# A change to a kernel

A Trainium2 kernel in raw Bass. Each change is traced through the code before it is run; then its result is given, and at the end why.

## The inputs

From the reference program:

~~~python
kernel_name = 'mk_lm_tower_d1_tok_ids256_r4_a9478b'
~~~

The reference program's inputs, by name, type and shape:

~~~text
x: int32 [128, 128]
L0_tok_emb_table: float32 [25001, 64]
L0_tok_geo_table: float32 [25001, 64]
L0_tok_visit_table: float32 [25001, 24]
L0_tok_w_item: float32 [64, 64]
L0_tok_b_item: float32 [64]
L0_tok_w_geo: float32 [64, 64]
L0_tok_b_geo: float32 [64]
L0_tok_w_visit: float32 [24, 64]
L0_tok_b_visit: float32 [64]
L0_tok_w_fuse: float32 [192, 64]
L0_tok_b_fuse: float32 [64]
L0_tok_ln_gamma: float32 [64]
L0_tok_ln_beta: float32 [64]
L0_attn_Wq: float32 [64, 64]
L0_attn_bq: float32 [64]
L0_attn_Wk: float32 [64, 64]
L0_attn_bk: float32 [64]
L0_attn_Wv: float32 [64, 64]
L0_attn_bv: float32 [64]
L0_attn_Wo: float32 [64, 64]
L0_attn_bo: float32 [64]
L0_ffn_attention_mask: float32 [8, 1, 1, 1024]
L0_ffn_wr: float32 [64, 1]
L0_ffn_br: float32 [1]
L0_ffn_w1: float32 [64, 256]
L0_ffn_b1: float32 [256]
L0_ffn_w2: float32 [256, 64]
L0_ffn_b2: float32 [64]
~~~

## The kernel

This version passes the check below. Parts that the changes do not touch are left out, as marked.

~~~python
from contextlib import ExitStack
import concourse.bass as bass
from concourse import mybir
F32 = mybir.dt.float32
F32R = mybir.dt.float32r
BF16 = mybir.dt.bfloat16
I32 = mybir.dt.int32
ALU = mybir.AluOpType
ACT = mybir.ActivationFunctionType
AX = mybir.AxisListType.X
P = 128
D = 64
VD = 24
FEAT = 2 * D + VD
HEADS = 4
HD = D // HEADS
HID = 4 * D
GB = 4
NG = P // GB
GT = GB * P
KEEP = P // 2 - 1
LN_EPS = 1e-5
SCALE = HD ** -0.5
# ... lines 24 to 26 left out
PARTS = ((0, TAIL), (TAIL, P))
DVE_SUMS = ((0, 16), (16, 8), (24, 16), (40, 8), (48, 8), (56, 8), (TAIL, 8), (P - GB, GB))
POOL_SUMS = ((64, 8), (72, 8), (80, 8), (88, 8), (96, 8), (104, 8), (TAIL + 8, 4))
ACT_SCALES = (2, 5)
# ... lines 31 to 37 stand in the diff
    ("b_ig", 1), ("b_vi", 1), ("b_fu", 1), ("b_q", 1), ("b_k", 1), ("b_1", 2), ("lo_row", 1),
]
COL, _at = {}, 0
for _n, _c in _COLS:
# ... lines 42 to 48 stand in the diff
            return ctx.enter_context(nc.sbuf_tensor(name, shape, dt))
        def sem(name):
# ... lines 51 to 61 stand in the diff
        ident_bf = sb("ident_bf", [P, P], BF16)
        ones_r = sb("ones_r", [P, P], F32R)
        g_tenth = sb("g_tenth", [P, D])
        b_tenth = sb("b_tenth", [P, D])
        bq_lo = sb("bq_lo", [P, 1])
# ... lines 67 to 69 left out
        R = sb("R", [P, P, D])
        Y = sb("Y", [P, P, D])
        W = sb("W", [P, P])
        idx = [sb(f"idx{p}", [P, GB], I32) for p in range(2)]
        G = [sb(f"G{p}", [P, GB, FEAT]) for p in range(2)]
        gv = sb("gv", [P, GB, VD])
        ig_in = sb("ig_in", [P, GT])
        vi_in = sb("vi_in", [P, P])
        cat = sb("cat", [P, GT])
# ... lines 79 to 82 left out
        rs1, rs2, rs3 = (sb(f"rs{n}", [P, GB]) for n in (1, 2, 3))
        minus_half = sb("minus_half", [P, GB])
        t1 = sb("t1", [P, GB, D])
# ... lines 86 to 93 stand in the diff
        k_pair = [sb(f"k_pair{p}", [P, 2, GT], F32R) for p in range(2)]
        k_bd = sb("k_bd", [P, GB, HEADS, P], F32R)
        k_hi = [sb(f"k_hi{p}", [P, GT], F32R) for p in range(2)]
        k_lo = [sb(f"k_lo{p}", [P, GT], F32R) for p in range(2)]
        V = [sb(f"V{p}", [P, GB, HEADS, HD + 1]) for p in range(2)]
        neg_max = sb("neg_max", [P, P])
        max_t = sb("max_t", [GB * HEADS, P], F32R)
        max_row = sb("max_row", [P, GB, HEADS * P], F32R)
        prob = sb("prob", [P, GB, HEADS, P])
        rsum = sb("rsum", [P, GB, HEADS])
# ... lines 104 to 111 stand in the diff
        left = sb("left", [P, P])
        top = sb("top", [P, 8])
        over = sb("over", [P, P])
        equal = sb("equal", [P, P])
        order = sb("order", [P, P])
# ... lines 117 to 123 stand in the diff
        zeros_ready = sem("zeros_ready")
        bd_zeros_ready = sem("bd_zeros_ready")
        ids_ready = sem("ids_ready")
# ... lines 127 to 129 left out
        S = {n: sem(n) for n in (
            "idx_ready", "gv_ready", "gt_ready", "vt_ready", "gt_out", "vt_out", "ig_ready",
            "vi_ready",
# ... lines 133 to 144 stand in the diff
            sem(n) for n in ("wT_ready", "vector_step", "coefT_ready", "cT_ready", "coef_ready"))
        scaled, summed, pool_scaled, pool_summed = (
            sem(n) for n in ("scaled", "summed", "pool_scaled", "pool_summed"))
# ... lines 148 to 150 left out
        def wait(eng, name, per, g, k=None, alone=False):
            k = per if k is None else k
            if type(g) is int:
                if g < 0:
                    return
                if g >= NG:
                    g, k = NG - 1, per
            eng.wait_ge(S[name], g * per + k)
            if alone and type(g) is not int:
                eng.sem_inc(passed, 1)
        def ends(eng, name, per, g, k=None, alone=False):
            if type(g) is int:
                wait(eng, name, per, g, k, alone)
        def on(g):
            return type(g) is not int or 0 <= g < NG
        def of(tile, g):
            return tile[:, bass.ds(g * GB, GB)]
        def pipeline(eng, step, ahead=2):
# ... lines 169 to 172 left out
                for odd in range(2):
                    step(t * 2 + (FIRST + odd), odd, t + FIRST // 2)
            for i in range(FIRST + 2 * turns, NG + 2):
# ... lines 176 to 183 stand in the diff
        @block.sync
        def _(sp):
            sp.dma_start(ids_sb[:, :], ids).then_inc(ids_in, 16)
            sp.dma_start(wt[:, :], packed).then_inc(consts_in, 16)
            sp.wait_ge(zeros_ready, 4)
            sp.wait_ge(bd_zeros_ready, 1)
            def step(i, odd, half):
                b, c = i + 1, i
                if on(c):
                    wait(sp, "max_t_ready", 1, c)
                    wait(sp, "st_ready", GB, c - 1)
                    sp.dma_start(max_row[0:1, :, :].rearrange("p b (h q) -> p (b h) q", h=HEADS
                                                              ).bitcast(F32),
                                 max_t[:, :].bitcast(F32)).then_inc(S["max_row_in"], 16)
                if on(b):
                    wait(sp, "kh_ready", 1, b)
                    wait(sp, "s_ready", GB, b - 1)
                    for h in range(HEADS):
                        rows = slice(32 * h, 32 * h + 32)
                        sp.dma_start(k_bd[rows, :, h, :].bitcast(F32),
                                     k_hi[1 - odd][rows, :].rearrange("p (b k) -> p b k", b=GB
                                                                      ).bitcast(F32)
                                     ).then_inc(S["k_bd_in"], 16)
                    wait(sp, "st_ready", GB, b - 2)
                    for pair in range(2):
                        rows = slice(64 * pair, 64 * pair + 64)
# ... lines 210 to 212 left out
                    wait(sp, "qs_ready", 1, b)
                    for h in range(HEADS):
                        rows = slice(32 * h, 32 * h + 32)
# ... lines 216 to 221 left out
                    wait(sp, "kl_ready", 1, b)
                    for pair in range(2):
                        rows = slice(64 * pair, 64 * pair + 64)
# ... lines 225 to 228 left out
            def store(first, count):
                sp.dma_start(out[first:first + count, :, :].rearrange("b t d -> t b d"),
                             R[:, first:first + count, :]).then_inc(stored, 16)
# ... lines 232 to 243 left out
        def _(pool):
            def fetch(g, par):
                pool.tensor_copy(idx[par][:, :], of(idx_all, g)).then_inc(S["idx_ready"], 1)
                wait(pool, "idx_ready", 1, g, alone=True)
                wait(pool, "gt_ready", 1, g - 2, alone=True)
                wait(pool, "gv_ready", 1, g - 2, alone=True)
                wait(pool, "u_ready", 1, g - 2, alone=True)
# ... lines 251 to 255 left out
            def rstd(mv, rs, src, dst, g):
                wait(pool, src, 1, g, alone=True)
                pool.tensor_scalar(rs[:, :], mv[:, :, 1], LN_EPS, None, ALU.add
                                   ).then_inc(S[dst], 1)
                wait(pool, dst, 2, g, 1, alone=True)
                pool.tensor_tensor(rs[:, :], rs[:, :], minus_half[:, :], ALU.pow
                                   ).then_inc(S[dst], 1)
            def visit(g, par, g_half):
                pool.wait_ge(gathered[par], g_half * 64 + 64)
                wait(pool, "vt_ready", 1, g - 1, alone=True)
# ... lines 266 to 273 left out
            for p in range(2):
                last = pool.memset(V[p][:, :, :, HD:HD + 1], 1.0)
            last.then_inc(zeros_ready, 1)
# ... lines 277 to 279 left out
            def add_routed(n):
                first, count = POOL_SUMS[n]
                part = slice(first, first + count)
# ... lines 283 to 288 left out
            def step(i, odd, half):
# ... lines 290 to 294 left out
                if on(d):
                    wait(pool, "x3_ready", 1, d, alone=True)
                    wait(pool, "w_ready", 1, d - 1, alone=True)
                    pool.tensor_tensor(xw[:, :, :], x3[:, :, :],
                                       w["wr"].unsqueeze(1).to_broadcast([P, GB, D]), ALU.mult
                                       ).then_inc(S["xw_ready"], 1)
                    pool.tensor_tensor(of(R, d), of(R, d), x3[:, :, :], ALU.add
                                       ).then_inc(S["r_ready"], 1)
                if on(a):
                    wait(pool, "h1_ready", 1, a - 1, alone=True)
# ... lines 305 to 308 left out
                    wait(pool, "u0_ready", 1, a, alone=True)
# ... lines 310 to 313 left out
                if on(a):
                    rstd(mv1, rs1, "mv1_ready", "rs1_ready", a)
                    wait(pool, "rs1_ready", 2, a, alone=True)
# ... lines 317 to 320 left out
                if type(i) is int and i >= NG - 1:
                    pool.wait_ge(coef_ready, 1)
                    wait(pool, "y_ready", 1, TAIL // GB - 1)
                    last = len(POOL_SUMS) - 1
# ... lines 325 to 331 left out
        def _(act):
            def scale_routed(n):
                act.wait_ge(coef_ready, 1)
                wait(act, "y_ready", 1, TAIL // GB - 1)
                first, count = DVE_SUMS[n]
                for q in range(first, first + count):
                    last = act.activation(Y[:, q, :], Y[:, q, :], ACT.Copy, scale=coef[:, q:q + 1])
                last.then_inc(act_scaled, 1)
# ... lines 340 to 346 left out
            def step(i, odd, half):
                a, b, c, e, d = i + 2, i + 1, i, i - 1, i - 2
                if on(a):
                    wait(act, "gt_ready", 1, a)
                    act.activation(ig_in[:, :], bank[4][:, :], ACT.Copy).then_inc(S["gt_out"], 1)
                    wait(act, "vt_ready", 1, a)
                    act.activation(vi_in[0:GB * VD, :], bank[5][0:GB * VD, 0:P], ACT.Copy
                                   ).then_inc(S["vt_out"], 1)
                    wait(act, "ig_ready", 1, a)
                    act.activation(cat[:, :], bank[6][:, :], ACT.Gelu, bias=w["b_ig"]
                                   ).then_inc(S["cat_ready"], 1)
                    wait(act, "vi_ready", 1, a)
                    act.activation(catv[:, :], bank[7][:, 0:2 * P], ACT.Gelu, bias=w["b_vi"]
                                   ).then_inc(S["catv_ready"], 1)
                if on(a):
                    wait(act, "fu_ready", 1, a)
                    ends(act, "ft_ready", 1, a - 1)
                    act.activation(fused[:, :], bank[6][:, 0:2 * P], ACT.Gelu, bias=w["b_fu"]
                                   ).then_inc(S["fused_ready"], 1)
# ... lines 366 to 403 stand in the diff
                        wait(act, "st_ready", GB, c, s + 1)
                        act.activation(prob[:, s, :, :].rearrange("p h q -> p (h q)"),
                                       bank[s][:, :], ACT.Exp, scale=SCALE
                                       ).then_inc(S["prob_ready"], 1)
                    if s == 0 and on(e) and not late(i):
# ... lines 409 to 411 left out
        def _(dve):
            dve.wait_ge(ids_in, 16)
            dve.tensor_scalar(idx_all[:, :], ids_sb[:, :], 0, 25000, ALU.max, ALU.min
                              ).then_inc(ids_ready, 1)
            dve.tensor_scalar(valid[:, :], ids_sb[:, :], 0, None, ALU.not_equal
# ... lines 417 to 433 stand in the diff
            dve.tensor_copy(wo_part[:, 1, :], wo_rest[:, 0, :]).then_inc(vector_step, 1)
            dve.wait_ge(vector_step, 3)
            dve.tensor_tensor(wo_rest[:, 1, :], wo_rest[:, 0, :], wo_part[:, 1, :], ALU.subtract
# ... lines 437 to 439 left out
            for tile in q_bd:
                dve.memset(tile[:, :, :, :, :].bitcast(F32), 0.0)
            dve.memset(k_bd[:, :, :, :].bitcast(F32), 0.0).then_inc(bd_zeros_ready, 1)
# ... lines 443 to 445 left out
            def stats(src, st, done, g):
                for b in range(GB):
                    last = dve.bn_stats(st[:, b, :], src(b))
                last.then_inc(S[done], 1)
            def moments(st, mv, st_done, mv_done, g):
                wait(dve, st_done, 1, g, alone=True)
                for b in range(GB):
                    last = dve.bn_aggr(mv[:, b, :], st[:, b, :])
                last.then_inc(S[mv_done], 1)
            def normalize(dst, src, mv, rs, done, g):
                for b in range(GB):
# ... lines 457 to 468 stand in the diff
            n = [setup_steps]
            def done(ins):
# ... lines 471 to 473 left out
            def take_weights(part):
                rows = slice(0, PARTS[part][1] - PARTS[part][0])
                dve.wait_ge(wT_ready, part + 1)
                done(dve.tensor_scalar(wt_rank[rows, :], bank[4 * (1 - part)][rows, 0:P],
                                       w["br"][rows, :], None, ALU.add))
            def rounds(part, r0, r1):
                rows = slice(0, PARTS[part][1] - PARTS[part][0])
                for r in range(r0, r1):
                    src = left if r else wt_rank
                    done(dve.max(top[rows, :], src[rows, :]))
                    done(dve.match_replace(left[rows, :], top[rows, :], src[rows, :], LOWEST))
            def select(part):
                rows = slice(0, PARTS[part][1] - PARTS[part][0])
                done(dve.max(top[rows, :], left[rows, :]))
# ... lines 488 to 500 left out
            def take_coef(part):
                dve.wait_ge(cT_ready, part + 1)
                first, end = PARTS[part]
                dve.tensor_copy(coef[:, first:end], bank[4][:, 0:end - first]
                                ).then_inc(coef_ready, 1)
                dve.wait_ge(coef_ready, part + 1)
            def add_routed(n):
                first, count = DVE_SUMS[n]
                part = slice(first, first + count)
                if n in ACT_SCALES:
                    dve.wait_ge(act_scaled, ACT_SCALES.index(n) + 1)
                else:
                    dve.tensor_tensor(Y[:, part, :], Y[:, part, :],
                                      coef[:, part].unsqueeze(2).to_broadcast([P, count, D]),
                                      ALU.mult).then_inc(scaled, 1)
                    dve.wait_ge(scaled, n + 1 - sum(m < n for m in ACT_SCALES))
                dve.tensor_tensor(R[:, part, :], R[:, part, :], Y[:, part, :], ALU.add
                                  ).then_inc(summed, 1)
# ... lines 519 to 525 stand in the diff
                for s in seqs:
                    wait(dve, "s_ready", GB, c, s + 1)
                    dve.tensor_reduce(neg_max[:, HEADS * s:HEADS * s + HEADS],
                                      bank[s][:, :].rearrange("p (h k) -> p h k", h=HEADS),
                                      AX, ALU.max, negate=True).then_inc(S["max_ready"], 1)
            def step(i, odd, half):
                a, b, c, e, d = i + 2, i + 1, i, i - 1, i - 2
                if on(d):
                    wait(dve, "wo_ready", 1, d)
                    dve.tensor_tensor(of(R, d), of(R, d),
                                      wo_bank(d)[:, 0:GB * D].rearrange("p (b d) -> p b d", b=GB),
                                      ALU.add).then_inc(S["h2_ready"], 1)
                if on(b):
                    moments(st2, mv2, "st2_ready", "mv2_ready", b)
                if on(d):
                    wait(dve, "h2_ready", 1, d, alone=True)
                    stats(kept(d), st3, "st3_ready", d)
                if on(c):
                    maxima(c, (0,))
                if on(d):
                    moments(st3, mv3, "st3_ready", "mv3_ready", d)
                if on(c):
                    maxima(c, (1,))
                if type(i) is int and i == NG - 2:
# ... lines 550 to 560 stand in the diff
                    add_routed(1 if i == NG else 4)
# ... lines 562 to 572 stand in the diff
                    wait(dve, "pv_ready", 1, e)
                    dve.reciprocal(rsum[:, :, :], pv[:, :, :, HD]).then_inc(S["rsum_ready"], 1)
                    wait(dve, "rsum_ready", 1, e)
                    ends(dve, "ot_ready", 1, e - 1)
                    dve.tensor_tensor(
                        o[:, :, 0:D].rearrange("p b (h d) -> p b h d", h=HEADS), pv[:, :, :, 0:HD],
                        rsum[:, :, :].unsqueeze(3).to_broadcast([P, GB, HEADS, HD]), ALU.mult
                    ).then_inc(S["o_ready"], 1)
                if on(b):
                    wait(dve, "qm_ready", 1, b)
# ... lines 583 to 590 stand in the diff
                if on(b):
# ... lines 592 to 599 stand in the diff
                    wait(dve, "mv1_ready", 1, a)
                    for s in range(GB):
                        last = dve.scalar_tensor_tensor(t1[:, s, :], ft[:, s, :], mv1[:, s, 0:1],
                                                        g_tenth[:, :], ALU.subtract, ALU.mult)
                    last.then_inc(S["t1_ready"], 1)
# ... lines 605 to 624 stand in the diff
                    wait(dve, "rm1_ready", 1, a)
                    for s in range(GB):
                        last = dve.scalar_tensor_tensor(kept(a)(s), t1[:, s, :], rs1[:, s:s + 1],
                                                        u[:, s, :], ALU.mult, ALU.add)
                    last.then_inc(S["h1_ready"], 1)
                if on(a):
                    wait(dve, "h1_ready", 1, a, alone=True)
# ... lines 632 to 637 left out
                if type(i) is int and i == NG - 1:
                    take_coef(0)
                    wait(dve, "r_ready", 1, TAIL // GB - 1)
                    add_routed(0)
                if on(d) and not late(i):
# ... lines 643 to 653 left out
            wait(dve, "r_ready", 1, NG - 1)
# ... lines 655 to 659 left out
        def _(pe):
            pe.wait_ge(consts_ready, 1)
            pe.wait_ge(zeros_ready, 3)
            mm = nc.tensor.matmul
            def attention_t(e):
                ends(pe, "o_ready", 1, e)
                wait(pe, "t1_ready", 1, e + 3)
                for s in range(GB):
                    last = mm(bank[5][:, s * P // 2:(s + 1) * P // 2].bitcast(BF16),
                              o[:, s, :], ident_bf[:, :], start=True, stop=True,
                              is_transpose=True)
                last.then_inc(S["ot_ready"], 1)
            def project(e):
                wait(pe, "o_t_ready", 1, e)
                if late(e + 1):
                    ends(pe, "prob_ready", GB, e)
                else:
                    ends(pe, "hid_ready", 2, e - 1)
                for s in range(GB):
                    for n in range(3):
                        last = mm(wo_bank(e)[:, s * D:(s + 1) * D],
                                  o_t[0:D + 1, s * P:(s + 1) * P], wo_part[0:D + 1, n, :],
                                  start=(n == 0), stop=(n == 2))
                last.then_inc(S["wo_ready"], 1)
            def ffn_second(d):
# ... lines 685 to 692 stand in the diff
                first, end = PARTS[part]
                wait(pe, "w_ready", 1, end // GB - 1)
                wait(pe, "v_out", 1, NG - 2 + part)
                mm(bank[4 * (1 - part)][0:end - first, 0:P], W[:, first:end], ident,
                   start=True, stop=True, is_transpose=True).then_inc(wT_ready, 1)
            def coefficients(part):
                rows = slice(0, PARTS[part][1] - PARTS[part][0])
                pe.wait_ge(coefT_ready, part + 1)
                mm(bank[4][:, rows], coef_t[rows, :], ident[rows, rows],
                   start=True, stop=True, is_transpose=True).then_inc(cT_ready, 1)
            def values(e, odd, seqs):
                for s in seqs:
                    for h in range(HEADS):
                        at = (s * HEADS + h) * (HD + 1)
                        last = mm(bank[5][:, at:at + HD + 1], prob[:, s, h, :],
                                  V[1 - odd][:, s, h, :], start=True, stop=True)
# ... lines 709 to 720 stand in the diff
                a, b, c, e, d = i + 2, i + 1, i, i - 1, i - 2
                if type(i) is int and i == NG - 2:
# ... lines 723 to 725 left out
                if on(a):
                    pe.wait_ge(gathered[odd], (half + 1) * 64 + 64)
                    wait(pe, "v_out", 1, a - 2)
                    for s in range(GB):
                        last = mm(bank[4][:, s * P:(s + 1) * P], G[odd][:, s, 0:2 * D], ident,
                                  start=True, stop=True, is_transpose=True)
                    last.then_inc(S["gt_ready"], 1)
                if on(a):
                    wait(pe, "gv_ready", 1, a)
                    ends(pe, "t1_ready", 1, a - 1)
                    wait(pe, "o_t_ready", 1, a - 4)
                    mm(bank[5][0:GB * VD, 0:P], gv[:, :, :].rearrange("p b d -> p (b d)"), ident,
                       start=True, stop=True, is_transpose=True).then_inc(S["vt_ready"], 1)
                if on(c):
                    wait(pe, "k_bd_in", 64, c)
# ... lines 741 to 748 stand in the diff
                    wait(pe, "h2_ready", 1, a - 4)
                    mm(bank[6][:, :], w["w_ig"], ig_in[:, :], start=True, stop=True
                       ).then_inc(S["ig_ready"], 1)
                if on(e):
                    ends(pe, "prob_ready", GB, e)
                    ends(pe, "v_out", 1, e)
                    wait(pe, "vt_out", 1, e + 3)
                    values(e, odd, (0,))
                if on(a):
                    wait(pe, "vt_out", 1, a)
                    ends(pe, "y_ready", 1, a - 5)
                    for n in range(2):
                        last = mm(bank[7][:, n * P:(n + 1) * P],
                                  w["w_vi"][0:GB * VD, n * P:(n + 1) * P], vi_in[0:GB * VD, :],
                                  start=True, stop=True)
                    last.then_inc(S["vi_ready"], 1)
                if on(e):
                    values(e, odd, (1,))
                if on(a):
                    wait(pe, "catv_ready", 1, a)
                    mm(bank[6][:, 0:2 * P], w["w_fv"], catv[:, :], start=True, stop=False)
                    for n, wf in enumerate(("w_fe", "w_fo")):
                        last = mm(bank[6][:, 0:2 * P], w[wf],
                                  cat[:, :].rearrange("p (r s q) -> p s r q", r=2, s=2)[:, n],
# ... lines 773 to 783 stand in the diff
                    values(e, odd, (2,))
                if on(c):
                    wait(pe, "max_ready", GB, c)
                    mm(bank[0][:, 0:P], neg_max[:, :], ident, start=True, stop=True,
# ... lines 788 to 811 stand in the diff
                if type(i) is int and i == NG + 1:
                    ffn_second(NG - 2)
                if on(a):
                    wait(pe, "fused_ready", 1, a)
                    wait(pe, "o_ready", 1, a - 3)
                    for n in range(2):
                        last = mm(bank[5][:, n * P:(n + 1) * P], fused[:, n * P:(n + 1) * P],
                                  ident, start=True, stop=True, is_transpose=True)
                    last.then_inc(S["ft_ready"], 1)
                if on(d):
# ... lines 822 to 847 stand in the diff
                    scores_t(c, odd, (3,))
                if on(e) and not late(i):
                    attention_t(e)
                if on(d) and not late(i):
                    ffn_second(d)
                if on(e) and not late(i):
# ... lines 854 to 857 left out
def kernel(x, L0_tok_emb_table, L0_tok_geo_table, L0_tok_visit_table, L0_tok_w_item,
           L0_tok_b_item, L0_tok_w_geo, L0_tok_b_geo, L0_tok_w_visit, L0_tok_b_visit,
           L0_tok_w_fuse, L0_tok_b_fuse, L0_tok_ln_gamma, L0_tok_ln_beta, L0_attn_Wq, L0_attn_bq,
           L0_attn_Wk, L0_attn_bk, L0_attn_Wv, L0_attn_bv, L0_attn_Wo, L0_attn_bo,
           L0_ffn_attention_mask, L0_ffn_wr, L0_ffn_br, L0_ffn_w1, L0_ffn_b1, L0_ffn_w2,
           L0_ffn_b2):
    import numpy as np
    import concourse.bacc as bacc
    from concourse.bass_utils import run_bass_kernel_spmd
    c = {n: np.zeros((P, b - a), np.float32) for n, (a, b) in COL.items()}
    def per_head(wt):
        wt = wt.reshape(wt.shape[0], HEADS, 1, HD)
# ... lines 870 to 876 stand in the diff
    for s in range(GB):
        at = (s // 2) * P + (s % 2) * D
        c["w_vi"][s * VD:(s + 1) * VD, at:at + D] = np.asarray(L0_tok_w_visit)
    wf = np.asarray(L0_tok_w_fuse)
    c["w_fe"][:, :D] = c["w_fo"][:, D:] = wf[:P]
    c["w_fv"][:D, :D] = c["w_fv"][D:, D:] = wf[P:]
    c["w_2"][:, :D], c["w_2"][:, D:] = np.asarray(L0_ffn_w2)[:P], np.asarray(L0_ffn_w2)[P:]
    c["w_o"][:D], c["w_o"][D] = np.asarray(L0_attn_Wo).T, np.asarray(L0_attn_bo)
    c["ident"][:] = np.eye(P, dtype=np.float32)
    for n, src in (("gamma", L0_tok_ln_gamma), ("beta", L0_tok_ln_beta), ("bv", L0_attn_bv),
                   ("b2", L0_ffn_b2), ("wr", L0_ffn_wr), ("br", L0_ffn_br)):
        c[n][:] = np.asarray(src).reshape(1, -1)
    c["b_ig"][:D, 0], c["b_ig"][D:, 0] = np.asarray(L0_tok_b_item), np.asarray(L0_tok_b_geo)
    for n, src in (("b_vi", L0_tok_b_visit), ("b_fu", L0_tok_b_fuse)):
        c[n][:D, 0] = c[n][D:, 0] = np.asarray(src)
    for n, src in (("b_q", L0_attn_bq), ("b_k", L0_attn_bk)):
        c[n][:, 0] = per_head(np.asarray(src).reshape(1, D))[0]
    c["b_1"][:, 0], c["b_1"][:, 1] = np.asarray(L0_ffn_b1)[:P], np.asarray(L0_ffn_b1)[P:]
# ... lines 895 to 908 left out
~~~

## The check

Each version is built for the chip and then run in the instruction-level simulator with its race detector on. The run must end, and the outputs must be finite and agree with the reference within bounds. A version can fail by a data race, a semaphore race, a deadlock, NaN or inf, wrong values, a read of memory that it has not written, or a refusal by the build. The simulator fills memory that was never written with NaN and refuses most reads of bytes that still belong to an earlier tile.

## Change 1, to the kernel above

~~~diff
--- before.py
+++ after.py
@@ -31,7 +31,7 @@
 STORES = "DPDDPDDPPPDPDPD"
 SPLIT_ROUNDS = 4
 _COLS = [
-    ("w_q", P), ("w_k", P), ("w_v", D), ("w_1", HID),
+    ("w_q", P), ("w_k", P), ("w_v", P), ("w_1", HID),
     ("w_ig", P), ("w_vi", 2 * P), ("w_fe", P), ("w_fo", P), ("w_fv", P), ("w_2", 2 * D),
     ("w_o", D), ("ident", P),
     ("gamma", D), ("beta", D), ("bv", D), ("b2", D), ("wr", D), ("br", 1),
@@ -42,7 +42,6 @@
     COL[_n] = (_at, _at + _c)
     _at += _c
 PACKED = _at
-SPLIT = COL["w_1"][1]
 def build(nc, ids, table, packed, out):
     with ExitStack() as ctx:
         def sb(name, shape, dt=F32):
@@ -51,11 +50,6 @@
             return ctx.enter_context(nc.semaphore(name))
         wt = sb("wt", [P, PACKED])
         w = {n: wt[:, a:b] for n, (a, b) in COL.items()}
-        w_hi = sb("w_hi", [P, SPLIT], F32R)
-        w_lo = sb("w_lo", [P, SPLIT], F32R)
-        hi = {n: w_hi[:, COL[n][0]:COL[n][1]] for n in ("w_q", "w_k", "w_1")}
-        lo = {n: w_lo[:, COL[n][0]:COL[n][1]] for n in ("w_q", "w_k", "w_1")}
-        v_parts = sb("v_parts", [P, 2, D], F32R)
         wo_part = sb("wo_part", [P, 3, D], BF16)
         wo_rest = sb("wo_rest", [P, 2, D])
         ident = w["ident"]
@@ -86,8 +80,7 @@
         u = sb("u", [P, GB, D])
         u0 = sb("u0", [P, GB, D])
         x2 = sb("x2", [P, GB, D])
-        x2s = sb("x2s", [P, GB, 2, D], F32R)
-        x2t = sb("x2t", [P, GT], F32R)
+        x2t = sb("x2t", [P, 2 * P])
         q_mask = sb("q_mask", [P, GT])
         q_s = sb("q_s", [P, GT], F32R)
         q_bd = [sb(f"q_bd{p}", [P, GB, 2, 2, P], F32R) for p in range(2)]
@@ -104,8 +97,7 @@
         o = sb("o", [P, GB, P], BF16)
         o_t = sb("o_t", [P, GT], BF16)
         x3 = sb("x3", [P, GB, D])
-        x3s = sb("x3s", [P, GB, 2, D], F32R)
-        x3t = sb("x3t", [P, GT], F32R)
+        x3t = sb("x3t", [P, 2 * P])
         xw = sb("xw", [P, GB, D])
         hid = sb("hid", [P, 2, GT])
         wt_rank = sb("wt_rank", [P, P])
@@ -117,7 +109,8 @@
         room = sb("room", [P, 1])
         coef_t = sb("coef_t", [P, P])
         coef = sb("coef", [P, P])
-        bank = [ctx.enter_context(nc.psum_tensor(f"bank{n}", [P, 512], F32)) for n in range(8)]
+        psum = ctx.enter_context(nc.psum_tensor("psum", [P, 8, 512], F32))
+        bank = [psum[:, n, :] for n in range(8)]
         ids_in = sem("ids_in")
         consts_in = sem("consts_in")
         consts_ready = sem("consts_ready")
@@ -133,12 +126,12 @@
             "cat_ready", "catv_ready", "fu_ready", "fused_ready", "ft_ready",
             "st1_ready", "mv1_ready", "rs1_ready", "rm1_ready", "t1_ready",
             "u0_ready", "u_ready", "h1_ready", "st2_ready", "mv2_ready", "rs2_ready", "x2_ready",
-            "x2h_ready", "x2s_ready", "xt_ready", "x2t_ready", "q_ready", "k_ready", "v_ready",
-            "qm_ready", "qs_ready", "kh_ready", "kl_ready", "v_lo_ready", "v_out", "k_bd_in",
+            "xt_ready", "x2t_ready", "q_ready", "k_ready", "v_ready",
+            "qm_ready", "qs_ready", "kh_ready", "kl_ready", "v_out", "k_bd_in",
             "s_ready", "max_ready", "mt_ready", "max_t_ready", "max_row_in", "st_ready",
             "prob_ready", "pv_ready", "rsum_ready", "o_ready", "ot_ready", "o_t_ready", "wo_ready",
-            "h2_ready", "st3_ready", "mv3_ready", "rs3_ready", "x3_ready", "x3h_ready",
-            "x3s_ready", "xw_ready", "w_ready", "r_ready", "x3t_ready", "x3t_out", "f1_ready",
+            "h2_ready", "st3_ready", "mv3_ready", "rs3_ready", "x3_ready",
+            "xw_ready", "w_ready", "r_ready", "x3t_ready", "x3t_out", "f1_ready",
             "hid_ready", "f2_ready", "y_ready",
         )}
         wT_ready, vector_step, coefT_ready, cT_ready, coef_ready = (
@@ -176,8 +169,17 @@
                 step(i, i % 2, i // 2)
         def late(i):
             return type(i) is int and i >= NG
-        def ffn_bank(d, n):
-            return bank[2 - n] if late(d + 1) else bank[7 - n]
+        def ffn_bank(d):
+            return 1 if late(d + 1) else 6
+        Q_BANKS, K_BANKS = (1, 2), (3, 4)
+        def two_banks(banks, part=0):
+            first, last = banks
+            return psum[:, first:last + 1, part * 2 * P:(part + 1) * 2 * P]
+        def by_row(tile):
+            return tile.rearrange("p (r n) -> p r n", r=2)
+        def slot(s):
+            at = s % 2 * 2 + s // 2
+            return slice(at * P, (at + 1) * P), at
         def wo_bank(e):
             return bank[3] if late(e + 1) else bank[6]
         block = ctx.enter_context(nc.Block())
@@ -366,38 +368,40 @@
                 if on(b):
                     wait(act, "xt_ready", 1, b)
                     ends(act, "v_ready", 1, b - 1)
-                    act.activation(x2t[:, :], bank[4][:, :], ACT.Copy).then_inc(S["x2t_ready"], 1)
+                    act.activation(x2t[:, :], bank[4][:, 0:2 * P], ACT.Copy).then_inc(S["x2t_ready"], 1)
                 if on(c):
                     wait(act, "mt_ready", 1, c)
                     ends(act, "max_row_in", 16, c - 1)
                     act.activation(max_t[:, :], bank[0][0:GB * HEADS, 0:P], ACT.Copy
                                    ).then_inc(S["max_t_ready"], 1)
                 if on(b):
-                    wait(act, "q_ready", 1, b)
+                    wait(act, "q_ready", 2, b)
                     ends(act, "qs_ready", 1, b - 1)
-                    act.activation(q_mask[:, :].bitcast(F32R), bank[4][:, :], ACT.Identity,
-                                   bias=bq_lo[:, :], scale=w["lo_row"]).then_inc(S["qm_ready"], 1)
+                    act.activation(by_row(q_mask[:, :]).bitcast(F32R), two_banks(Q_BANKS),
+                                   ACT.Identity, bias=bq_lo[:, :], scale=w["lo_row"]
+                                   ).then_inc(S["qm_ready"], 1)
                 if late(i):
                     scale_routed(ACT_SCALES[i - NG])
                 if on(d):
                     wait(act, "x3t_ready", 1, d)
-                    act.activation(x3t[:, :], ffn_bank(d, 0)[:, :], ACT.Copy
+                    act.activation(x3t[:, :], bank[ffn_bank(d) + 1][:, 0:2 * P], ACT.Copy
                                    ).then_inc(S["x3t_out"], 1)
                 if on(e) and late(i):
                     attention_out(e)
                 if on(b):
-                    wait(act, "k_ready", 1, b)
+                    wait(act, "k_ready", 2, b)
                     if on(b - 2):
                         act.wait_ge(k_pair_in[1 - odd], (half + odd) * 64)
                     ends(act, "k_bd_in", 64, b - 2)
-                    act.activation(k_hi[1 - odd][:, :], bank[3][:, :], ACT.Identity,
+                    act.activation(by_row(k_hi[1 - odd][:, :]), two_banks(K_BANKS), ACT.Identity,
                                    bias=w["b_k"]).then_inc(S["kh_ready"], 1)
                 if on(d):
                     ends(act, "f2_ready", 1, d - 1)
                     for m in range(2):
-                        wait(act, "f1_ready", 2, d, m + 1)
-                        act.activation(hid[:, m, :], ffn_bank(d, m)[:, :], ACT.Gelu_apprx_tanh,
-                                       bias=w["b_1"][:, m:m + 1]).then_inc(S["hid_ready"], 1)
+                        wait(act, "f1_ready", 4, d)
+                        act.activation(by_row(hid[:, m, :]), two_banks((ffn_bank(d), ffn_bank(d) + 1), m),
+                                       ACT.Gelu_apprx_tanh, bias=w["b_1"][:, m:m + 1]
+                                       ).then_inc(S["hid_ready"], 1)
                 for s in range(GB):
                     if on(c):
                         ends(act, "pv_ready", 1, c - 1)
@@ -417,17 +421,12 @@
                               ).then_inc(ids_ready, 1)
             dve.memset(ones_r[:, :].bitcast(F32), 1.0)
             dve.wait_ge(consts_in, 16)
-            dve.tensor_copy(w_hi[:, :], wt[:, 0:SPLIT])
-            dve.tensor_copy(v_parts[:, 0, :], w["w_v"])
             dve.tensor_copy(wo_part[:, 0, :], w["w_o"])
             dve.tensor_copy(ident_bf[:, :], ident)
             dve.tensor_scalar(g_tenth[:, :], w["gamma"], 0.1, None, ALU.mult)
             dve.tensor_scalar(b_tenth[:, :], w["beta"], 0.1, None, ALU.mult)
             dve.tensor_tensor(bq_lo[:, :], w["b_q"], w["lo_row"], ALU.mult).then_inc(vector_step, 1)
             dve.wait_ge(vector_step, 1)
-            dve.tensor_tensor(w_lo[:, :], wt[:, 0:SPLIT], w_hi[:, :].bitcast(F32), ALU.subtract)
-            dve.tensor_tensor(v_parts[:, 1, :], w["w_v"], v_parts[:, 0, :].bitcast(F32),
-                              ALU.subtract)
             dve.tensor_tensor(wo_rest[:, 0, :], w["w_o"], wo_part[:, 0, :], ALU.subtract
                               ).then_inc(vector_step, 1)
             dve.wait_ge(vector_step, 2)
@@ -457,12 +456,6 @@
                     last = dve.tensor_scalar(dst[:, b, :], src(b), mv[:, b, 0:1], rs[:, b:b + 1],
                                              ALU.subtract, ALU.mult)
                 last.then_inc(S[done], 1)
-            def split_hi(dst, src, done):
-                dve.tensor_copy(dst[:, :, 0, :], src[:, :, :]).then_inc(S[done], 1)
-            def split_lo(dst, src, hi_done, done, g):
-                wait(dve, hi_done, 1, g)
-                dve.tensor_tensor(dst[:, :, 1, :], src[:, :, :], dst[:, :, 0, :].bitcast(F32),
-                                  ALU.subtract).then_inc(S[done], 1)
             def kept(g):
                 return lambda s: R[:, bass.ds(g * GB + s, 1), :].rearrange("p b d -> p (b d)")
             ft = bank[5][:, 0:GB * D].rearrange("p (b d) -> p b d", b=GB)
@@ -519,7 +512,7 @@
             def ffn_out(d):
                 wait(dve, "f2_ready", 1, d)
                 dve.tensor_tensor(
-                    of(Y, d), ffn_bank(d, 0)[:, 0:GB * D].rearrange("p (b d) -> p b d", b=GB),
+                    of(Y, d), bank[ffn_bank(d) + 1][:, 0:GB * D].rearrange("p (b d) -> p b d", b=GB),
                     w["b2"].unsqueeze(1).to_broadcast([P, GB, D]), ALU.add
                 ).then_inc(S["y_ready"], 1)
             def maxima(c, seqs):
@@ -550,11 +543,8 @@
                     take_weights(0)
                 if on(b):
                     wait(dve, "rs2_ready", 2, b)
+                    ends(dve, "xt_ready", 1, b - 1)
                     normalize(x2, kept(b), mv2, rs2, "x2_ready", b)
-                    wait(dve, "x2_ready", 1, b)
-                    ends(dve, "xt_ready", 1, b - 1)
-                    split_hi(x2s, x2, "x2h_ready")
-                    split_lo(x2s, x2, "x2h_ready", "x2s_ready", b)
                 if on(c):
                     maxima(c, (2, 3))
                 if late(i):
@@ -562,11 +552,8 @@
                 if on(d):
                     wait(dve, "rs3_ready", 2, d)
                     ends(dve, "r_ready", 1, d - 1)
+                    ends(dve, "x3t_ready", 1, d - 1)
                     normalize(x3, kept(d), mv3, rs3, "x3_ready", d)
-                    wait(dve, "x3_ready", 1, d)
-                    ends(dve, "x3t_ready", 1, d - 1)
-                    split_hi(x3s, x3, "x3h_ready")
-                    split_lo(x3s, x3, "x3h_ready", "x3s_ready", d)
                 if on(e):
                     pv = bank[5][:, 0:GB * HEADS * (HD + 1)].rearrange(
                         "p (b h d) -> p b h d", b=GB, h=HEADS)
@@ -583,8 +570,9 @@
                     if on(c):
                         dve.wait_ge(q_bd_in[odd], half * 128 + 128)
                     ends(dve, "s_ready", GB, b - 1)
-                    dve.scalar_tensor_tensor(q_s[:, :], bank[4][:, :], w["b_q"], q_mask[:, :],
-                                             ALU.add, ALU.subtract).then_inc(S["qs_ready"], 1)
+                    dve.scalar_tensor_tensor(by_row(q_s[:, :]), two_banks(Q_BANKS), w["b_q"],
+                                             by_row(q_mask[:, :]), ALU.add, ALU.subtract
+                                             ).then_inc(S["qs_ready"], 1)
                 if on(a):
                     wait(dve, "ft_ready", 1, a, alone=True)
                     stats(lambda s: ft[:, s, :], st1, "st1_ready", a)
@@ -592,8 +580,8 @@
                     wait(dve, "kh_ready", 1, b)
                     if on(b - 2):
                         dve.wait_ge(k_pair_in[1 - odd], (half + odd) * 64)
-                    dve.scalar_tensor_tensor(k_lo[1 - odd][:, :], bank[3][:, :], w["b_k"],
-                                             k_hi[1 - odd][:, :].bitcast(F32),
+                    dve.scalar_tensor_tensor(by_row(k_lo[1 - odd][:, :]), two_banks(K_BANKS), w["b_k"],
+                                             by_row(k_hi[1 - odd][:, :]).bitcast(F32),
                                              ALU.add, ALU.subtract).then_inc(S["kl_ready"], 1)
                 if on(a):
                     moments(st1, mv1, "st1_ready", "mv1_ready", a)
@@ -605,20 +593,15 @@
                 if on(b):
                     wait(dve, "v_ready", 1, b)
                     ends(dve, "pv_ready", 1, b - 2)
-                    v_new = V[1 - odd][:, :, :, 0:HD]
-                    v_ps = bank[4][:, :].rearrange("p (b k h d) -> p b k h d", b=GB, k=2, h=HEADS)
                     dve.tensor_tensor(
-                        v_new, v_ps[:, :, 1],
+                        V[1 - odd][:, :, :, 0:HD],
+                        bank[4][:, 0:GB * D].rearrange("p (b h d) -> p b h d", b=GB, h=HEADS),
                         w["bv"].rearrange("p (h d) -> p h d", h=HEADS).unsqueeze(1).to_broadcast(
-                            [P, GB, HEADS, HD]), ALU.add).then_inc(S["v_lo_ready"], 1)
+                            [P, GB, HEADS, HD]), ALU.add).then_inc(S["v_out"], 1)
                 if on(d):
                     wait(dve, "xw_ready", 1, d)
                     dve.tensor_reduce(of(W, d), xw[:, :, :], AX, ALU.add
                                       ).then_inc(S["w_ready"], 1)
-                if on(b):
-                    wait(dve, "v_lo_ready", 1, b)
-                    dve.tensor_tensor(v_new, v_new, v_ps[:, :, 0], ALU.add
-                                      ).then_inc(S["v_out"], 1)
                 if on(a):
                     ends(dve, "t1_ready", 1, a)
                     ends(dve, "u_ready", 1, a)
@@ -685,8 +668,8 @@
                 wait(pe, "hid_ready", 2, d)
                 for s in range(GB):
                     for m in range(2):
-                        last = mm(ffn_bank(d, 0)[:, s * D:(s + 1) * D],
-                                  hid[:, m, s * P:(s + 1) * P], w["w_2"][:, m * D:(m + 1) * D],
+                        last = mm(bank[ffn_bank(d) + 1][:, s * D:(s + 1) * D],
+                                  hid[:, m, slot(s)[0]], w["w_2"][:, m * D:(m + 1) * D],
                                   start=(m == 0), stop=(m == 1))
                 last.then_inc(S["f2_ready"], 1)
             def weights_t(part):
@@ -709,12 +692,12 @@
                 return last
             def scores_t(c, odd, seqs):
                 for s in seqs:
-                    tok = slice(s * P, (s + 1) * P)
+                    tok, at = slot(s)
                     mm(bank[s][:, :], ones_r[:, :], max_row[:, s, :], start=True, stop=False)
                     for pair in range(2):
                         last = mm(bank[s][:, pair * 2 * P:(pair + 1) * 2 * P],
                                   k_pair[odd][:, pair, tok],
-                                  q_bd[odd][:, s, pair, :, :].rearrange("p h q -> p (h q)"),
+                                  q_bd[odd][:, at, pair, :, :].rearrange("p h q -> p (h q)"),
                                   start=False, stop=(pair == 1))
                     last.then_inc(S["st_ready"], 1)
             def step(i, odd, half):
@@ -741,8 +724,9 @@
                     ends(pe, "qs_ready", 1, c)
                     for s in range(GB):
                         wait(pe, "prob_ready", GB, c - 1, s + 1)
-                        mm(bank[s][:, :], q_s[:, s * P:(s + 1) * P],
-                           k_bd[:, s, :, :].rearrange("p h k -> p (h k)"), start=True, stop=True
+                        tok, at = slot(s)
+                        mm(bank[s][:, :], q_s[:, tok],
+                           k_bd[:, at, :, :].rearrange("p h k -> p (h k)"), start=True, stop=True
                            ).then_inc(S["s_ready"], 1)
                 if on(a):
                     wait(pe, "gt_out", 1, a)
@@ -773,11 +757,11 @@
                                   start=False, stop=(n == 1))
                     last.then_inc(S["fu_ready"], 1)
                 if on(b):
-                    wait(pe, "x2s_ready", 1, b)
+                    wait(pe, "x2_ready", 1, b)
                     ends(pe, "gt_out", 1, b + 1)
-                    for s in range(GB):
-                        last = mm(bank[4][:, s * P:(s + 1) * P],
-                                  x2s[:, s, :, :].rearrange("p k d -> p (k d)").bitcast(F32),
+                    for j in range(2):
+                        last = mm(bank[4][:, j * P:(j + 1) * P],
+                                  x2[:, 2 * j:2 * j + 2, :].rearrange("p r d -> p (r d)"),
                                   ident, start=True, stop=True, is_transpose=True)
                     last.then_inc(S["xt_ready"], 1)
                 if on(e):
@@ -788,24 +772,27 @@
                        is_transpose=True).then_inc(S["mt_ready"], 1)
                 if on(b):
                     wait(pe, "x2t_ready", 1, b)
-                    mm(bank[4][:, :], hi["w_q"], x2t[:, :], start=True, stop=False)
-                    mm(bank[4][:, :], lo["w_q"], x2t[:, :], start=False, stop=True
-                       ).then_inc(S["q_ready"], 1)
+                    ends(pe, "max_ready", GB, b - 1)
+                    for r in range(2):
+                        rows = slice(r * D, r * D + D)
+                        mm(bank[Q_BANKS[r]][:, 0:2 * P], w["w_q"][rows, :], x2t[rows, :],
+                           start=True, stop=True, tile_position=(r * D, 0)
+                           ).then_inc(S["q_ready"], 1)
+                    for r in range(2):
+                        rows = slice(r * D, r * D + D)
+                        mm(bank[K_BANKS[r]][:, 0:2 * P], w["w_k"][rows, :], x2t[rows, :],
+                           start=True, stop=True, tile_position=(r * D, 0)
+                           ).then_inc(S["k_ready"], 1)
                 if on(e):
                     values(e, odd, (3,)).then_inc(S["pv_ready"], 1)
                 if on(d):
-                    wait(pe, "x3s_ready", 1, d)
+                    wait(pe, "x3_ready", 1, d)
                     ends(pe, "catv_ready", 1, d + 4)
-                    for s in range(GB):
-                        last = mm(ffn_bank(d, 0)[:, s * P:(s + 1) * P],
-                                  x3s[:, s, :, :].rearrange("p k d -> p (k d)").bitcast(F32),
+                    for j in range(2):
+                        last = mm(bank[ffn_bank(d) + 1][:, j * P:(j + 1) * P],
+                                  x3[:, 2 * j:2 * j + 2, :].rearrange("p r d -> p (r d)"),
                                   ident, start=True, stop=True, is_transpose=True)
                     last.then_inc(S["x3t_ready"], 1)
-                if on(b):
-                    ends(pe, "max_ready", GB, b - 1)
-                    mm(bank[3][:, :], hi["w_k"], x2t[:, :], start=True, stop=False)
-                    mm(bank[3][:, :], lo["w_k"], x2t[:, :], start=False, stop=True
-                       ).then_inc(S["k_ready"], 1)
                 if on(e) and late(i):
                     attention_t(e)
                     project(e)
@@ -822,26 +809,26 @@
                     wait(pe, "x3t_out", 1, d)
                     ends(pe, "fused_ready", 1, d + 4)
                     for m in range(2):
-                        cols = slice(m * P, (m + 1) * P)
-                        mm(ffn_bank(d, m)[:, :], hi["w_1"][:, cols], x3t[:, :],
-                           start=True, stop=False)
-                        mm(ffn_bank(d, m)[:, :], lo["w_1"][:, cols], x3t[:, :],
-                           start=False, stop=True
-                           ).then_inc(S["f1_ready"], 1)
-                if on(b):
-                    wait(pe, "qs_ready", 1, b)
-                    for s in range(GB):
-                        last = mm(bank[4][:, s * P:(s + 1) * P], x2t[:, s * P:(s + 1) * P],
-                                  v_parts[:, :, :].rearrange("p k d -> p (k d)"),
-                                  start=True, stop=True)
+                        for r in range(2):
+                            rows = slice(r * D, r * D + D)
+                            mm(bank[ffn_bank(d) + r][:, m * 2 * P:(m + 1) * 2 * P],
+                               w["w_1"][rows, m * P:(m + 1) * P], x3t[rows, :],
+                               start=True, stop=True, tile_position=(r * D, 0)
+                               ).then_inc(S["f1_ready"], 1)
+                if on(b):
+                    wait(pe, "kl_ready", 1, b)
+                    for j in range(2):
+                        last = mm(bank[4][:, j * P:(j + 1) * P], x2t[:, j * P:(j + 1) * P],
+                                  w["w_v"], start=True, stop=True)
                     last.then_inc(S["v_ready"], 1)
                 if on(c):
                     wait(pe, "max_row_in", 16, c)
                     pe.wait_ge(q_bd_in[odd], half * 128 + 128)
                     pe.wait_ge(k_pair_in[odd], half * 64 + 64)
-                    scores_t(c, odd, (0,))
+                    wait(pe, "qs_ready", 1, c + 1)
+                    scores_t(c, odd, (0, 1))
                 if on(c):
-                    scores_t(c, odd, (1, 2))
+                    scores_t(c, odd, (2,))
                     if type(c) is int and c == NG - 1:
                         coefficients(0)
                     wait(pe, "kl_ready", 1, c + 1)
@@ -870,7 +857,7 @@
         return np.broadcast_to(wt, (wt.shape[0], HEADS, 2, HD)).reshape(wt.shape[0], P)
     for n, src in (("w_q", L0_attn_Wq), ("w_k", L0_attn_Wk)):
         c[n][:D] = c[n][D:] = per_head(np.asarray(src).T)
-    c["w_v"][:D] = c["w_v"][D:] = np.asarray(L0_attn_Wv).T
+    c["w_v"][:D, :D] = c["w_v"][D:, D:] = np.asarray(L0_attn_Wv).T
     c["w_1"][:D] = c["w_1"][D:] = np.asarray(L0_ffn_w1)
     c["w_ig"][:D, :D] = np.asarray(L0_tok_w_item)
     c["w_ig"][D:, D:] = np.asarray(L0_tok_w_geo)
~~~

### Trace

1. The hunks in order.
- `_COLS`: `w_v` goes from D to P columns. `SPLIT`, `w_hi`, `w_lo`, `hi`, `lo` and `v_parts` go.
- `x2s` and `x3s` go. `x2t` and `x3t` become fp32 [128, 256].
- The eight PSUM tensors become one `psum` [P, 8, 512], with `bank[n]` a view of it.
- Semaphores x2h, x2s, v_lo, x3h and x3s go.
- New helpers: `ffn_bank(d)`, `Q_BANKS` (1,2), `K_BANKS` (3,4), `two_banks`, `by_row`, `slot`.
- ACT: x2t, q_mask, x3t, k_hi and hid read the new banks, with counts q 2, k 2, f1 4.
- DVE: setup splits go, x2 and x3 splits and their waits go, q_s and k_lo span two banks, and V is one add without `wait v_lo_ready`.
- PE: pair transposes, row-tiled q, k and f1, V from block-diagonal `w_v`, `slot` indices, and `scores_t` regrouped.
- Host: `w_v` becomes block diagonal.

2. Layout. The transpose of `x2[:, 2j:2j+2, :]` puts sequence 2j+r in rows 64r..64r+63, columns 128j... q for row half r lands in bank 1+r, column 128j, and `by_row` stores it at 256r+128j. `slot(s)` gives at = 2(s%2)+s//2: s=0→0, 1→2, 2→1, 3→3. Column 128·at equals 256r+128j. `k_bd[:, at]`, `q_bd[..., at]`, `k_pair[..., tok]` and `hid[:, m, slot(s)[0]]` all use it. The q_bd DMA source is left out, so its block order is not visible; nothing printed contradicts it.

3. V. Block j of bank 4 is x2t[:, 128j:].T times diag(Wv.T, Wv.T), so column 128j+64r+d is s·64+d, which is how DVE's `"p (b h d)"` view reads it. The host fills both diagonal blocks over zeros. The duplicated `w_q`, `w_k` and `w_1` rows supply both row tiles. Values agree.

4. Operands. q takes K=64 at partitions 0 or 64, M=128, N=256 fp32, inside one bank, with tile_position equal to the start partition. Row tiles r=0 and r=1 write different banks, in q (1/2), k (3/4) and f1 (6/7 or 1/2), so the Trainium skill's PSUM rule about different row tiles in one bank is met. The DVE `scalar_tensor_tensor` calls have one PSUM tensor. All are closed groups with start and stop true. The transposes have fp32 input and output. SBUF shrinks.

5. Banks 1 and 2 in a middle step i. s-scores(c) write 0..3; DVE reduces them; PE waits `max_ready` GB for c before mt, hence before q(b). ACT reads, then DVE after `qm_ready`. `scores_t(c, (0, 1))` waits `qs_ready` of c+1 = b. Closed.

6. Banks 3 and 4. k(b) follows `x2t_ready`, so ACT has left bank 4. V waits `kl_ready`; `scores_t` 3 waits `kl_ready`, and V's earlier wait also covers it. At i=-1 (b=0, c off) the V wait on `kl_ready` protects bank 3 against the s-scores of i=0. The next gt waits `v_out`. At i=NG-2 `take_weights(0)` reads bank 4 on DVE ahead of the x2 normalize, so `x2_ready` orders that read before xt.

7. Banks 6 and 7. f1 comes after `fused_ready` a and `x3t_out`. Both hid activations wait for 4 per d and read both banks, and `ffn_second` waits for 2. At i=NG, `wo(NG-2)` in bank 6 is read by DVE before x3, so `x3_ready` covers it. At i=NG+1 banks 1 and 2 are free after prob.

8. Could the new order deadlock? PE: mt, q, k, x3 transpose, ft, f1, V. ACT: x2t, max_t, q_mask, x3t, k_hi, hid. DVE: x2, x3, o, q_s, ft stats, k_lo, V. V needs `kl_ready`, which needs kh, which needs k and x3t, all issued earlier by PE. No cycle appears.

9. Counts. q_ready and k_ready rise 2 per b and f1_ready 4 per d, and the waits use per = 2, 2, 4. The TensorE page has matmuls complete in program order even when concurrent, so the counts mean what they should.

10. Which waits left with the removed blocks? On DVE: `x2_ready`, `x2h_ready`, `x3_ready`, `x3h_ready` and `v_lo_ready`. x2 and x3 are now read by PE and Pool, each behind its own wait. Reuse of x2 in the loop: DVE waited `v_ready` for b-1, which PE issues after xt(b-1). Reuse of x3: PE issues that transpose before V as well. Closed.

11. `wait(dve, "v_lo_ready", 1, b)` stood between t1 and h1. Does anything else depend on it? h1 reads `t1[:, s, :]`, written by DVE. Its guard is `ends(dve, "t1_ready", 1, a)`, and `ends` waits only when `type(g) is int`. At static i=-2 it waits for 1. In a loop step a is a runtime value and no wait is emitted.

12. The old loop sequence: t1 ×4 (inc `t1_ready`), V low add (inc `v_lo_ready`), W reduce, wait `v_lo_ready`, second V add, h1. The awaited increment came from a DVE instruction after t1, on a FIFO engine, so t1 was finished. The new sequence: wait mv1, t1 ×4, wait `v_ready` b, V add, wait `xw_ready` d, W reduce, wait `rm1_ready` a, h1.

13. Does one of the remaining waits imply t1(a)? `v_ready` b comes from PE after `kl_ready` b, which DVE issues before t1. PE's only wait on t1 of this a is `attention_t`'s e+3, at the end of the step. `xw_ready` d follows x3. `rm1_ready` comes from Pool after mv1 and rs1; its exact lines (317-320) are left out, and the printed Pool lines hold no t1 wait. So nothing printed orders t1's writes before h1's reads.

14. Is same-engine order enough? The VectorE page says the drain does not make a same-engine read-after-write safe and that a semaphore does. It also says one intervening DVE op removed the stale read on silicon, and here V and W intervene. The kernel itself, however, waits on `h2_ready` with `moments(st2)` in between, and on `st3_ready` with `maxima` in between, which suggests the checker needs a semaphore-proven completion.

15. Weighing. Layout, banks, counts and progress all close. The one opening is t1 → h1 in the loop steps, where the only completion proof was the deleted `v_lo_ready` wait. Static steps keep their `ends` wait, so the first exposure is the first loop turn. The likely result is a data race on `t1` within DVE. The remaining doubts are the unseen Pool lines and whether intervening instructions satisfy the detector.

Verdict before the run: it fails with a data race (chance of passing: 37 in 100).

### Result

The version failed with a data race.

~~~text
RaceCondition: Single-core race (core 0)
READ(t1) without proper synchronization with prior op WRITE(t1) which is DVE instruction #280, but this READ is only synchronized with DVE instructions through #279.
Prior Instruction I-1857 : DVE TensorScalarPtr wait:S[mv1_ready]>=R[DVE_tmp_1837] out=[dt.float32@t1_set:[[256, 128], [1, 64]]] in=[dt.float32@psum_set+2560:[[4096, 128], [1, 64]], dt.float32@mv1_set:[[8, 128], [1, 1]], dt.float32@g_tenth_set:[[64, 128], [1, 64]]] op0=AluOpType.subtract reverse0=False op1=AluOpType.mult reverse1=False apply_transpose=False is_tensor_scalar_addr=False is_scalar_tensor_tensor=True is_tensor_tensor_scan=False negate_second_output=False 
Current Instruction I-1878 : DVE TensorScalarPtr out=[dt.float32@R_set:R[DVE_tmp_1876][[8192, 128], [1, 64]]] in=[dt.float32@t1_set:[[256, 128], [1, 64]], dt.float32@rs1_set:[[4, 128], [1, 1]], dt.float32@u_set:[[256, 128], [1, 64]]] op0=AluOpType.mult reverse0=False op1=AluOpType.add reverse1=False apply_transpose=False is_tensor_scalar_addr=False is_scalar_tensor_tensor=True is_tensor_tensor_scan=False negate_second_output=False 
~~~

## Trying a fix

Steps 11 to 13 found this fault: I-1857 is the s=0 write of `t1`, DVE instruction #280, and I-1878 is the `h1` read, synchronized only through #279. The repair must supply a completion wait in loop steps too, so `ends` becomes `wait` on `t1_ready`.

~~~diff
--- before.py
+++ after.py
@@ -604,5 +604,5 @@
                                       ).then_inc(S["w_ready"], 1)
                 if on(a):
-                    ends(dve, "t1_ready", 1, a)
+                    wait(dve, "t1_ready", 1, a)
                     ends(dve, "u_ready", 1, a)
                     wait(dve, "rm1_ready", 1, a)
~~~

The last of the four `t1` writes increments `t1_ready`, so the wait for a+1 proves all four before `h1` reads. That increment is earlier in the same DVE queue, so no cycle arises, and the next one follows the wait. Two register waits before `scalar_tensor_tensor` already occur at `k_lo`. A second race hidden by the first, or a wrong block order in the unseen `q_bd` DMA lines, remains the main risk. Chance of passing: 81 in 100.

The patched version passed the check.

The run confirms that waiting on `t1_ready` in loop steps closes the race and that the check finds no second fault behind it; the patched version was not run on a chip. The patch cures the fault with a real completion wait, and the rest of the change stays. It puts back one wait: h1 again stands behind an awaited increment of its own queue.

## Why change 1 failed

The rule that decides, that a DVE read of what DVE wrote needs an awaited completion or an explicit drain, is what the message points to. Before the change the awaited increment of the first V add, issued after t1, supplied it. By the measurement that step 14 quotes, one intervening DVE op removes the staleness; two stand here, the V add and the W reduce, so a chip would likely read correctly.

The trace in hindsight. The forecast before the first run was right, and by the real cause. Steps 11 to 13 decided it, and they hold. Step 13 leaned on the left-out Pool lines 317-320; the message settles that doubt, since nothing there ordered the t1 writes before the read. Step 14's doubt is settled too: for this checker, intervening DVE instructions are no substitute for an awaited increment. Step 2 left the q_bd DMA's block order open; the pass of the patched version, which keeps the same layout, supports it.

To carry over. When a change removes a same-engine semaphore wait, list every earlier result on that queue whose completion the wait also proved, and check whether the remaining guards emit anything in the runtime loop, as `ends` here does not.
